# A change to a kernel

A Trainium2 kernel in Tile for eight cores. Each change is traced through the code before it is run; then its result is given, and at the end why.

## The inputs

From the reference program:

~~~python
kernel_name = 'mk_metaformer_d1_conv_nhwc256_f90abe'
~~~

The reference program's inputs, by name, type and shape, before any split over the cores:

~~~text
x: bfloat16 [4, 64, 64, 256]
L0_conv_kernel: bfloat16 [3, 3, 256, 256]
L0_conv_bias: bfloat16 [256]
L0_conv_offset_kernel: bfloat16 [3, 3, 256, 27]
L0_conv_offset_bias: bfloat16 [27]
L0_ffn_router_w: bfloat16 [8, 256]
L0_ffn_w1: bfloat16 [8, 256, 256]
L0_ffn_b1: bfloat16 [8, 256]
L0_ffn_w2: bfloat16 [8, 256, 256]
L0_ffn_b2: bfloat16 [8, 256]
~~~

## The kernel

This version passes the check below.

~~~python
import numpy as np
import concourse.bass as bass
from concourse import mybir
from concourse.libnrt import PhysicalAddress, get_dma_mask_from_physical, logical_to_physical_core_id
from concourse.masks import make_identity
F32 = mybir.dt.float32
BF16 = mybir.dt.bfloat16
FP16 = mybir.dt.float16
I32 = mybir.dt.int32
I16 = mybir.dt.int16
ALU = mybir.AluOpType
ACT = mybir.ActivationFunctionType
AX = mybir.AxisListType
NG = 16
NE = 8
Y_LIM = 4.5
X_LIM = 5.5
def input_shard_spec():
    return {"x": (("core_a", "core_b"), None, None, None)}
def _tables():
    p = np.arange(128)
    c4, r = (p % 64) % 4, p // 64
    k = np.arange(9)
    base = np.zeros((128, 2, 9), np.float32)
    base[:, 0, :] = (r - 0.5)[:, None] + (k // 3 - 1)[None, :]
    base[:, 1, :] = (c4 - 1.5)[:, None] + (k % 3 - 1)[None, :]
    wc = np.zeros((128, 2), np.float32)
    wc[:, 0] = (p % 40) // 4 - 4.5
    wc[:, 1] = 4 * (p // 40) + p % 4 - 5.5
    msk = np.ones((2, 128, 20), np.float32)
    msk[0, :, 0:2] = 0.0
    msk[1, :, 18:20] = 0.0
    org = np.zeros((2, 128, 2, 16), np.float32)
    for hh in range(2):
        org[hh, :, 0, :] = 32 * hh + 2 * np.arange(16)[None, :]
        org[hh, :, 1, :] = (4 * ((p % 64) // 4))[:, None]
    return base, wc, msk, org
def kernel(tc, ins, outs):
    nc = tc.nc
    V, S, T, G, SP = nc.vector, nc.scalar, nc.tensor, nc.gpsimd, nc.sync
    x, out = ins["x"], outs[0]
    pid = nc.partition_id()
    h = pid % 2
    base_np, wc_np, msk_np, org_np = _tables()
    base_d = nc.inline_tensor(base_np, name="t_base")
    wc_d = nc.inline_tensor(wc_np, name="t_wc")
    msk_d = nc.inline_tensor(msk_np, name="t_msk")
    org_d = nc.inline_tensor(org_np, name="t_org")
    from contextlib import ExitStack
    with ExitStack() as st:
        cp = st.enter_context(tc.tile_pool(name="const", bufs=1))
        sp = st.enter_context(tc.tile_pool(name="small", bufs=2))
        dp = st.enter_context(tc.tile_pool(name="dram", bufs=1, space=bass.MemoryType.DRAM))
        pp = st.enter_context(tc.tile_pool(name="psum", bufs=1, space=bass.MemoryType.PSUM))
        wp = st.enter_context(tc.tile_pool(name="work", bufs=2))
        xpad = dp.tile([18, 40, 4, 256], BF16, name="xpad")
        co = dp.tile([NG, 3, 128, 9], FP16, name="co")
        cbd = dp.tile([4, NE * 512], BF16, name="cbd")
        xfull = dp.tile([4096, 256], BF16, name="xfull")
        X = cp.tile([128, 20, 256], BF16, name="X")
        xf = x[0]
        def rows(r0, n):
            return xf[bass.ds(r0, n), :, :].rearrange("(i r) c d -> (r c) i d", r=2)
        SP.dma_start(out=X[:, 0:2, :], in_=rows(28 * h, 4))
        SP.dma_start(out=X[:, 2:6, :], in_=rows(32 * h, 8))
        SP.dma_start(out=X[:, 6:10, :], in_=rows(32 * h + 8, 8))
        SP.dma_start(out=X[:, 10:14, :], in_=rows(32 * h + 16, 8))
        SP.dma_start(out=X[:, 14:18, :], in_=rows(32 * h + 24, 8))
        SP.dma_start(out=X[:, 18:20, :], in_=rows(28 * h + 32, 4))
        msk = cp.tile([128, 20], F32, name="msk")
        S.dma_start(out=msk[:], in_=msk_d[bass.ds(h, 1), :, :].rearrange("o p i -> (o p) i"))
        Wof = cp.tile([128, 18, 27], BF16, name="Wof")
        S.dma_start(out=Wof[:], in_=ins["L0_conv_offset_kernel"].rearrange("a b (h p) f -> p (a b h) f", p=128))
        ob = cp.tile([1, 27], BF16, name="ob")
        S.dma_start(out=ob[:], in_=ins["L0_conv_offset_bias"].rearrange("(o f) -> o f", o=1))
        base = cp.tile([128, 2, 9], F32, name="base")
        S.dma_start(out=base[:], in_=base_d[:, :, :])
        wcs = cp.tile([128, 2], F32, name="wcs")
        S.dma_start(out=wcs[:], in_=wc_d[:, :])
        cb_ = cp.tile([128, 256], BF16, name="cb_")
        S.dma_start(out=cb_[:], in_=ins["L0_conv_bias"].rearrange("(o f) -> o f", o=1).broadcast_to([128, 256]))
        b1r = cp.tile([16, 128], BF16, name="b1r")
        S.dma_start(out=b1r[:], in_=ins["L0_ffn_b1"].rearrange("e (h p) -> (e h) p", p=128))
        b2 = cp.tile([8, 256], BF16, name="b2")
        S.dma_start(out=b2[:], in_=ins["L0_ffn_b2"][:, :])
        rwr = cp.tile([8, 256], BF16, name="rwr")
        S.dma_start(out=rwr[:], in_=ins["L0_ffn_router_w"][:, :])
        ident = cp.tile([128, 128], BF16, name="ident")
        make_identity(nc, ident[:])
        ones = cp.tile([1, 128], BF16, name="ones")
        V.memset(ones[:], 1.0)
        onec = cp.tile([128, 1], BF16, name="onec")
        V.memset(onec[:], 1.0)
        zer = cp.tile([40, 4 * 256], BF16, name="zer")
        V.memset(zer[:], 0.0)
        G.dma_start(out=xpad[0].rearrange("r c d -> r (c d)"), in_=zer[:])
        G.dma_start(out=xpad[17].rearrange("r c d -> r (c d)"), in_=zer[:])
        nwc = cp.tile([128, 2], F32, name="nwc")
        Wc = cp.tile([128, 18, 256], BF16, name="Wc")
        w1 = cp.tile([128, NE, 2, 256], BF16, name="w1")
        w2 = cp.tile([128, NE, 2, 256], BF16, name="w2")
        b1 = cp.tile([128, 16], F32, name="b1")
        rw = cp.tile([128, 2, 8], BF16, name="rw")
        mhalf = cp.tile([128, 8], F32, name="mhalf")
        V.memset(mhalf[:], -0.5)
        def rsqrt_pool(var, n, eps, y):
            ve = sp.tile([128, n], F32, name=f"ve{n}")
            G.tensor_scalar(ve[:], var, eps, None, ALU.add)
            G.tensor_tensor(y, ve[:], mhalf[:, 0:n], ALU.pow)
        def rsqrt(var, n, eps, y):
            ve = sp.tile([128, n], F32, name=f"rs_ve{n}")
            V.tensor_scalar(ve[:], var, eps, None, ALU.add)
            ii = sp.tile([128, n], I32, name=f"rs_i{n}")
            V.tensor_scalar(ii[:], ve[:].bitcast(I32), 1, None, ALU.logical_shift_right)
            V.tensor_scalar(y.bitcast(I32), ii[:], -1.0, float(0x5F3759DF), ALU.mult, ALU.add)
            t = sp.tile([128, n], F32, name=f"rs_t{n}")
            for _ in range(3):
                V.tensor_tensor(t[:], y, y, ALU.mult)
                V.scalar_tensor_tensor(t[:], t[:], -0.5, ve[:], ALU.mult, ALU.mult)
                V.scalar_tensor_tensor(y, t[:], 1.5, y, ALU.add, ALU.mult)
        def layer_norm_tiles(src, dst, n, eps, mask):
            mv = sp.tile([128, n, 2], F32, name=f"mv{n}")
            for i in range(n):
                bs = sp.tile([128, 6], F32, name="bs")
                V.bn_stats(bs[:], src[:, i, :])
                V.bn_aggr(mv[:, i, :], bs[:])
            rstd = sp.tile([128, n], F32, name=f"rstd{n}")
            rsqrt(mv[:, :, 1], n, eps, rstd[:])
            if mask is not None:
                V.tensor_tensor(rstd[:], rstd[:], mask, ALU.mult)
            for i in range(n):
                V.tensor_scalar(dst[:, i, :], src[:, i, :], mv[:, i, 0:1], rstd[:, i:i + 1], ALU.subtract, ALU.mult)
        p1 = tc.tile_pool(name="p1", bufs=1)
        p1s = p1.__enter__()
        xnT = p1s.tile([128, 3, 2, 36, 64], BF16, name="xnT")
        G.memset(xnT[:, 0, :, :, 0:1], 0.0)
        G.memset(xnT[:, 2, :, :, 63:64], 0.0)
        cot = cp.tile([128, NG, 3, 9], FP16, name="cot")
        far = cp.tile([128, 4, 2], F32, name="far")
        xns, pos = {}, {}
        TS = [(0, 5), (5, 10), (10, 15), (15, 20)]
        GS = [(0, 2), (2, 7), (7, 12), (12, 16)]
        mvs, rss, nms = {}, {}, {}
        def a_st(ch):
            t0, t1 = TS[ch]
            n = t1 - t0
            mv = mvs[ch] = sp.tile([128, n, 2], F32, name="mvA")
            bs = sp.tile([128, n, 6], F32, name="bsA")
            for i in range(n):
                V.bn_stats(bs[:, i, :], X[:, t0 + i, :])
            for i in range(n):
                V.bn_aggr(mv[:, i, :], bs[:, i, :])
            rs = rss[ch] = sp.tile([128, n], F32, name="rsA")
            rsqrt_pool(mv[:, :, 1], n, 1e-6, rs[:])
            G.tensor_tensor(rs[:], rs[:], msk[:, t0:t1], ALU.mult)
        def a_xn(ch):
            t0, t1 = TS[ch]
            n, mv, rs = t1 - t0, mvs[ch], rss[ch]
            xn = xns[ch] = p1s.tile([128, n, 256], BF16, name="xn", tag="xn", bufs=4)
            nv = n if ch == 0 else 3
            if nv < n:
                nm = sp.tile([128, n], F32, name="nmA")
                V.scalar_tensor_tensor(nm[:], mv[:, :, 0], -1.0, rs[:], ALU.mult, ALU.mult)
            for i in range(nv):
                V.tensor_scalar(xn[:, i, :], X[:, t0 + i, :], mv[:, i, 0:1], rs[:, i:i + 1], ALU.subtract, ALU.mult)
            for i in range(nv, n):
                S.activation(xn[:, i, :], X[:, t0 + i, :], ACT.Identity, bias=nm[:, i:i + 1], scale=rs[:, i:i + 1])
        def a_xs(ch):
            for i in range(*TS[ch]):
                SP.dma_start(out=xpad[1:17, 2 * i].rearrange("q c d -> q (c d)"), in_=xns[ch][0:64, i - TS[ch][0], :])
        def a_xw(ch):
            for i in range(*TS[ch]):
                G.dma_start(out=xpad[1:17, 2 * i + 1].rearrange("q c d -> q (c d)"), in_=xns[ch][64:128, i - TS[ch][0], :])
        def a_rows(ch):
            tiles = [i for i in range(*TS[ch]) if 1 <= i <= 18]
            return tiles, 2 * tiles[0] - 2, 2 * tiles[-1]
        def a_tp(ch):
            xn = xns[ch]
            tiles, ro, re = a_rows(ch)
            for hh in range(2):
                pt = pp.tile([128, len(tiles), 128], BF16, name="pt", tag="cv", bufs=2)
                for m, i in enumerate(tiles):
                    T.transpose(pt[:, m, :], xn[:, i - TS[ch][0], 128 * hh:128 * hh + 128], ident[:])
                S.copy(xnT[:, 1, hh, ro:re, :], pt[:].rearrange("p n (r c) -> p (n r) c", r=2))
        def a_sh(ch):
            _, ro, re = a_rows(ch)
            for hh in range(2):
                src = xnT[:, 1, hh, ro:re, :]
                V.tensor_copy(xnT[:, 0, hh, ro:re, 1:64], src[:, :, 0:63])
                V.tensor_copy(xnT[:, 2, hh, ro:re, 0:63], src[:, :, 1:64])
        def a_off(ch):
            g0, g1 = GS[ch]
            po = pos[ch] = pp.tile([128, g1 - g0, 27], F32, name="po", tag="ph2", bufs=2)
            for g in range(g0, g1):
                T.matmul(po[:, g - g0, :], lhsT=ones[:], rhs=ob[:], start=True, stop=False)
                n = 0
                for k in range(9):
                    for hh in range(2):
                        n += 1
                        r0 = 2 * g + k // 3 + 1
                        T.matmul(po[:, g - g0, :], lhsT=xnT[:, k % 3, hh, r0:r0 + 2, :], rhs=Wof[:, 2 * k + hh, :],
                                 start=False, stop=(n == 18))
        def a_co(ch):
            g0, g1 = GS[ch]
            m, po = g1 - g0, pos[ch]
            th = sp.tile([128, m, 9], F32, name=f"th{m}")
            S.activation(th[:], po[:, :, 18:27], ACT.Tanh, scale=0.5)
            V.tensor_tensor(cot[:, g0:g1, 0:2, :], po[:, :, 0:18].rearrange("p g (k a) -> p g a k", a=2),
                            base[:].rearrange("p (o a) k -> p o a k", o=1).broadcast_to([128, m, 2, 9]), ALU.add)
            V.tensor_scalar(cot[:, g0:g1, 2, :], th[:], 0.5, 0.5, ALU.mult, ALU.add)
            SP.dma_start(out=co[g0:g1].rearrange("g a p k -> p (g a) k"), in_=cot[:, g0:g1].rearrange("p g a k -> p (g a) k"))
            ab = sp.tile([128, m, 2, 9], FP16, name=f"ab{m}")
            V.tensor_scalar(ab[:].bitcast(I16), cot[:, g0:g1, 0:2, :].bitcast(I16), 0x7FFF, None, ALU.bitwise_and)
            V.tensor_reduce(far[:, ch, :], ab[:].rearrange("p g a k -> p a g k"), axis=AX.XY, op=ALU.max)
        Ss, wins, cobs = {}, {}, {}
        def fetch(g):
            cob = cobs[g] = wp.tile([128, 3, 1152], FP16, name="cob", bufs=5)
            SP.dma_start(out=cob[0:120].rearrange("p a t -> p (a t)"), in_=bass.AP(co.tensor, co[g].offset, [[0, 120], [1, 3456]]))
            win = wins[g] = wp.tile([120, 16, 256], BF16, name="win", bufs=4)
            for d in range(3):
                SP.dma_start(out=win[40 * d:40 * d + 40],
                             in_=xpad[d:d + 16, 2 * g:2 * g + 10].rearrange("q r c d -> (r c) q d"))
        def weights_y(g, M=G):
            cob = cobs[g][0:120]
            V.tensor_scalar(cob[:, 0], cob[:, 0, :], wcs[0:120, 0:1], None, ALU.subtract)
            V.tensor_scalar(cob[:, 0].bitcast(I16), cob[:, 0].bitcast(I16), 0x7FFF, None, ALU.bitwise_and)
            V.tensor_scalar(cob[:, 0], cob[:, 0], 1.0, 1.0, ALU.min, ALU.subtract)
            M.tensor_tensor(cob[:, 0], cob[:, 0], cob[:, 2], ALU.mult)
        def weights_xa(g):
            cob = cobs[g][0:120]
            S.activation(cob[:, 1], cob[:, 1], ACT.Abs, bias=nwc[0:120, 1:2])
        def weights_xb(g):
            cob = cobs[g][0:120]
            V.tensor_scalar(cob[:, 1], cob[:, 1], 1.0, 1.0, ALU.min, ALU.subtract)
        def weights2(g):
            cob = cobs[g][0:120]
            V.tensor_tensor(cob[:, 1], cob[:, 1], cob[:, 0], ALU.mult)
            Ss[g] = cob[:, 1].rearrange("p (r j c k) -> p r j c k", r=2, j=16, c=4)
        bils = {}
        def hats(g, fill=lambda: None):
            win, Sv = wins[g], Ss[g]
            bil = bils[g] = wp.tile([128, 2, 9, 128], BF16, name="bil", bufs=2)
            j0 = 0
            for nj in (6, 5, 5):
                for hh in range(2):
                    ph = pp.tile([128, 512], F32, name="ph", bufs=4)
                    ov = ph[:, 0:72 * nj].rearrange("p (k r j c) -> p r j c k", k=9, r=2, j=nj)
                    for jj in range(nj):
                        T.matmul(ov[:, :, jj], lhsT=win[:, j0 + jj, 128 * hh:128 * hh + 128],
                                 rhs=Sv[:, :, j0 + jj], start=True, stop=True)
                    bo = bil[:, hh].rearrange("p k (r q) -> p (k r) q", r=2)[:, :, 4 * j0:4 * (j0 + nj)]
                    src = ph[:, 0:72 * nj].rearrange("p (k q) -> p k q", q=4 * nj)
                    if hh == 1 and j0 < 11:
                        V.tensor_copy(bo, src)
                    else:
                        S.copy(bo, src)
                    if hh == 1 and j0 < 11:
                        fill()
                j0 += nj
        def far_samples():
            with tc.tile_pool(name="slow", bufs=1) as fp, tc.tile_pool(name="slow2", bufs=2) as f2:
                org = fp.tile([128, 2, 16], F32, name="org")
                SP.dma_start(out=org[:], in_=org_d[bass.ds(h, 1)].rearrange("o p a g -> (o p) a g"))
                with tc.For_i(0, 16, 1) as it:
                    xi = f2.tile([128, 2, 256], BF16, name="xi")
                    SP.dma_start(out=xi[:], in_=xf[bass.ds(it * 4, 4), :, :].rearrange("(i r) c d -> (r c) i d", r=2))
                    xo = f2.tile([128, 2, 256], BF16, name="xo")
                    layer_norm_tiles(xi, xo, 2, 1e-6, None)
                    SP.dma_start(out=xfull[bass.ds(it * 256, 256), :].rearrange("(i p) d -> p i d", p=128), in_=xo[:])
                shp = [128, 16, 9]
                ft = lambda nm: fp.tile(shp, F32, name=nm)
                W, inw, pos = [[None] * 2, [None] * 2], [[None] * 2, [None] * 2], [[None] * 2, [None] * 2]
                for a, (sh, lo, hi) in enumerate(((0.5, -4.0, 5.0), (1.5, -4.0, 7.0))):
                    u, f0, tmp = ft(f"u{a}"), ft(f"f{a}"), ft(f"tmp{a}")
                    V.tensor_scalar(u[:], cot[:, :, a, :], 100.0, -100.0, ALU.min, ALU.max)
                    V.tensor_scalar(u[:], u[:], sh, None, ALU.add)
                    V.tensor_scalar(f0[:], u[:], -0.5, None, ALU.add)
                    V.tensor_scalar(f0[:], f0[:], 12582912.0, None, ALU.add)
                    V.tensor_scalar(f0[:], f0[:], -12582912.0, None, ALU.add)
                    for c in range(2):
                        if c:
                            V.tensor_scalar(f0[:], f0[:], 1.0, None, ALU.add)
                        w, iw, ps = ft(f"w{a}{c}"), ft(f"iw{a}{c}"), ft(f"ps{a}{c}")
                        V.tensor_tensor(w[:], u[:], f0[:], ALU.subtract)
                        V.tensor_scalar(tmp[:], w[:], -1.0, None, ALU.mult)
                        V.tensor_tensor(w[:], w[:], tmp[:], ALU.max)
                        V.tensor_scalar(w[:], w[:], -1.0, 1.0, ALU.mult, ALU.add)
                        V.tensor_scalar(w[:], w[:], 0.0, None, ALU.max)
                        V.tensor_scalar(iw[:], f0[:], lo, None, ALU.is_ge)
                        V.tensor_scalar(tmp[:], f0[:], hi, None, ALU.is_le)
                        V.tensor_tensor(iw[:], iw[:], tmp[:], ALU.mult)
                        V.tensor_tensor(ps[:], f0[:], org[:, a, :].rearrange("p (g o) -> p g o", o=1).broadcast_to(shp), ALU.add)
                        V.tensor_scalar(tmp[:], ps[:], 0.0, None, ALU.is_ge)
                        V.tensor_tensor(w[:], w[:], tmp[:], ALU.mult)
                        V.tensor_scalar(tmp[:], ps[:], 63.0, None, ALU.is_le)
                        V.tensor_tensor(w[:], w[:], tmp[:], ALU.mult)
                        V.tensor_scalar(ps[:], ps[:], 0.0, 63.0, ALU.max, ALU.min)
                        W[a][c], inw[a][c], pos[a][c] = w, iw, ps
                wt = fp.tile([128, 16, 36], F32, name="wt")
                ix = fp.tile([128, 16, 36], I32, name="ix")
                tq = ft("tq")
                for cy in range(2):
                    for cx in range(2):
                        sl = slice(9 * (2 * cy + cx), 9 * (2 * cy + cx) + 9)
                        V.tensor_tensor(tq[:], inw[0][cy][:], inw[1][cx][:], ALU.mult)
                        V.tensor_scalar(tq[:], tq[:], -1.0, 1.0, ALU.mult, ALU.add)
                        V.tensor_tensor(tq[:], tq[:], W[0][cy][:], ALU.mult)
                        V.tensor_tensor(tq[:], tq[:], W[1][cx][:], ALU.mult)
                        V.tensor_tensor(wt[:, :, sl], tq[:], cot[:, :, 2, :], ALU.mult)
                        V.scalar_tensor_tensor(tq[:], pos[0][cy][:], 64.0, pos[1][cx][:], ALU.mult, ALU.add)
                        V.tensor_copy(ix[:, :, sl], tq[:])
                with tc.For_i(0, 16, 1) as it:
                    wg = f2.tile([128, 36], F32, name="wg")
                    V.tensor_copy(wg[:], wt[:, bass.ds(it, 1), :].rearrange("p o q -> p (o q)"))
                    ig = f2.tile([128, 36], I32, name="ig")
                    V.tensor_copy(ig[:], ix[:, bass.ds(it, 1), :].rearrange("p o q -> p (o q)"))
                    pc = pp.tile([128, 256], F32, name="pcs", tag="ph2", bufs=2)
                    for k in range(9):
                        acc = None
                        for c in range(4):
                            q = 9 * c + k
                            gt = f2.tile([128, 256], BF16, name="gt")
                            G.indirect_dma_start(out=gt[:], out_offset=None, in_=xfull[:, :],
                                                 in_offset=bass.IndirectOffsetOnAxis(ap=ig[:, q:q + 1], axis=0))
                            na = f2.tile([128, 256], F32 if c < 3 else BF16, name="ac" if c < 3 else "acb")
                            if c == 0:
                                V.tensor_scalar(na[:], gt[:], wg[:, q:q + 1], None, ALU.mult)
                            else:
                                V.scalar_tensor_tensor(na[:], gt[:], wg[:, q:q + 1], acc[:], ALU.mult, ALU.add)
                            acc = na
                        ptf = pp.tile([128, 2, 128], BF16, name="ptf", tag="ph", bufs=4)
                        for hh in range(2):
                            T.transpose(ptf[:, hh, :], acc[:, 128 * hh:128 * hh + 128], ident[:])
                        sm = f2.tile([128, 2, 128], BF16, name="sm")
                        V.tensor_copy(sm[:], ptf[:])
                        for hh in range(2):
                            T.matmul(pc[:], lhsT=sm[:, hh, :], rhs=Wc[:, 2 * k + hh, :],
                                     start=(k == 0 and hh == 0), stop=(k == 8 and hh == 1))
                    xg = X[:, bass.ds(it + 2, 1), :].rearrange("p o d -> p (o d)")
                    V.tensor_tensor(xg, xg, pc[:], ALU.add)
        ms = st.enter_context(tc.manual_schedule())
        for k in range(3):
            SP.dma_start(out=Wc[:, 6 * k:6 * k + 6, :], in_=ins["L0_conv_kernel"][k].rearrange("b (h p) f -> p (b h) f", p=128))
        a_st(0)
        a_st(1)
        a_xn(0)
        a_xs(0)
        a_xw(0)
        a_tp(0)
        a_st(2)
        a_xn(1)
        a_xs(1)
        a_xw(1)
        a_tp(1)
        a_sh(0)
        a_off(0)
        a_st(3)
        a_xn(2)
        a_tp(2)
        a_co(0)
        fetch(0)
        fetch(1)
        a_xw(2)
        a_sh(1)
        a_off(1)
        G.tensor_scalar(nwc[:], wcs[:], -1.0, None, ALU.mult)
        a_xn(3)
        a_xw(3)
        a_tp(3)
        a_sh(2)
        a_off(2)
        a_sh(3)
        a_off(3)
        a_co(1)
        fetch(2)
        weights_xa(0)
        weights_y(0, V)
        weights_xb(0)
        weights2(0)
        a_co(2)
        a_co(3)
        fm = sp.tile([128, 2], F32, name="fm")
        V.tensor_reduce(fm[:], far[:].rearrange("p c a -> p a c"), axis=AX.X, op=ALU.max)
        fy = sp.tile([128, 1], F32, name="fy")
        V.tensor_scalar(fy[:], fm[:, 0:1], X_LIM - Y_LIM, None, ALU.add)
        fb = sp.tile([128, 1], BF16, name="fb")
        V.tensor_tensor(fy[:], fy[:], fm[:, 1:2], ALU.max)
        V.tensor_scalar(fb[:], fy[:], X_LIM, None, ALU.is_gt)
        hats(0)
        pf = pp.tile([1, 256], F32, name="pf", tag="cv", bufs=2)
        T.matmul(pf[:, 0:1], lhsT=onec[:], rhs=fb[:], start=True, stop=True)
        fi = sp.tile([1, 1], I32, name="fi")
        V.tensor_copy(fi[:], pf[:, 0:1])
        pt = pp.tile([128, 3, 16], BF16, name="ptb", tag="cv", bufs=2)
        T.transpose(pt[:, 0, 0:16], b1r[:], ident[0:16, 0:16])
        T.transpose(pt[:, 1, 0:8], rwr[:, 0:128], ident[0:8, 0:8])
        T.transpose(pt[:, 2, 0:8], rwr[:, 128:256], ident[0:8, 0:8])
        V.tensor_copy(b1[:], pt[:, 0, :])
        V.tensor_copy(rw[:], pt[:, 1:3, 0:8])
        state, toks = {}, {}
        def conv(g, part):
            if part == 0:
                pcs[g] = pp.tile([128, 256], F32, name="pc", tag="cv", bufs=2)
            for n in (range(10) if part == 0 else range(10, 18)):
                T.matmul(pcs[g][:], lhsT=bils[g][:, n % 2, n // 2, :], rhs=Wc[:, n, :], start=(n == 0), stop=(n == 17))
        pcs = {}
        conv(0, 0)
        conv(0, 1)
        weights_xa(1)
        weights_y(1, V)
        weights_xb(1)
        weights2(1)
        weights_xa(2)
        weights_y(2)
        weights_xb(2)
        fetch(3)
        a_xs(2)
        a_xs(3)
        p1.__exit__(None, None, None)
        flag = nc.values_load(fi[0:1, 0:1], min_val=0, max_val=128)
        with tc.If(flag > 0):
            far_samples()
        mp = st.enter_context(tc.tile_pool(name="moe", bufs=2))
        O = [cp.tile([128, 4, 256], BF16, name=f"O{b}") for b in range(4)]
        EV = dp.tile([NG * 8, 128, 256], BF16, name="EV")
        def begin(b):
            state[b] = dict(
                tokT=mp.tile([128, 2, 512], BF16, name="tokT", bufs=3),
                lg=sp.tile([128, 4, 8], F32, name="lg"),
                basef=mp.tile([128, 4, 256], F32, name="basef", bufs=3))
        xbs = {}
        def residual(g):
            xbs[g] = wp.tile([128, 256], F32, name="xb", bufs=3)
            G.tensor_tensor(xbs[g][:], X[:, g + 2, :], cb_[:], ALU.add)
        def ln2(g):
            pc = pcs[g]
            t = wp.tile([128, 256], F32, name="t", bufs=3)
            V.tensor_tensor(t[:], pc[:], xbs[g][:], ALU.add)
            bs = sp.tile([128, 6], F32, name="bs2")
            mv = sp.tile([128, 2], F32, name="mv2")
            V.bn_stats(bs[:], t[:])
            V.bn_aggr(mv[:], bs[:])
            rstd = sp.tile([128, 1], F32, name="rstdB", bufs=3)
            nm = sp.tile([128, 1], F32, name="nm2", bufs=3)
            nmm = sp.tile([128, 1], F32, name="nmm2")
            G.tensor_scalar(nmm[:], mv[:, 0:1], -1.0, None, ALU.mult)
            rsqrt_pool(mv[:, 1:2], 1, 1e-5, rstd[:])
            G.tensor_tensor(nm[:], nmm[:], rstd[:], ALU.mult)
            lns[g] = t, nm, rstd
        lns = {}
        def ln2b(g):
            t, nm, rstd = lns[g]
            tok = toks[g] = wp.tile([128, 256], BF16, name="tok")
            S.activation(tok[:], t[:], ACT.Identity, bias=nm[:], scale=rstd[:])
            G.tensor_tensor(state[g // 4]["basef"][:, g % 4, :], t[:], tok[:], ALU.add)
        def tr(g):
            s, gb, tok = state[g // 4], g % 4, toks[g]
            pt = pp.tile([128, 2, 128], BF16, name="pt2", tag="cv", bufs=2)
            for hh in range(2):
                T.transpose(pt[:, hh, :], tok[:, 128 * hh:128 * hh + 128], ident[:])
            S.copy(s["tokT"][:, :, 128 * gb:128 * gb + 128], pt[:])
        def logits(g):
            s, gb = state[g // 4], g % 4
            pl = pp.tile([128, 8], F32, name="pl", tag="cv", bufs=2)
            for hh in range(2):
                T.matmul(pl[:], lhsT=s["tokT"][:, hh, 128 * gb:128 * gb + 128], rhs=rw[:, hh, :], start=(hh == 0), stop=(hh == 1))
            V.tensor_copy(s["lg"][:, gb, :], pl[:])
        def router(b):
            s = state[b]
            lg = s["lg"]
            bc = lambda ap: ap.broadcast_to([128, 4, 8])
            m8 = sp.tile([128, 4, 8], F32, name="m8")
            for i in range(4):
                V.max(m8[:, i, :], lg[:, i, :])
            d = sp.tile([128, 4, 8], F32, name="d")
            V.tensor_tensor(d[:], lg[:], bc(m8[:, :, 0:1]), ALU.subtract)
            mk = sp.tile([128, 4, 8], F32, name="mk")
            V.tensor_tensor(mk[:], lg[:], bc(m8[:, :, 1:2]), ALU.is_ge)
            th = sp.tile([128, 4, 8], F32, name="th2")
            S.activation(th[:], d[:], ACT.Tanh, scale=0.5)
            den = sp.tile([128, 4, 8], F32, name="den")
            V.tensor_scalar(den[:], th[:], -1.0, 1.0, ALU.mult, ALU.add)
            V.reciprocal(den[:], den[:])
            V.scalar_tensor_tensor(d[:], th[:], 1.0, den[:], ALU.add, ALU.mult)
            em = sp.tile([128, 4, 8], F32, name="em")
            V.tensor_tensor(em[:], d[:], mk[:], ALU.mult)
            z = sp.tile([128, 4, 1], F32, name="z")
            V.tensor_reduce(z[:, :, 0], d[:], axis=AX.X, op=ALU.add)
            z2 = sp.tile([128, 4, 1], F32, name="z2")
            V.tensor_reduce(z2[:, :, 0], em[:], axis=AX.X, op=ALU.add)
            V.scalar_tensor_tensor(z[:], z[:], 1e-12, z2[:], ALU.mult, ALU.max)
            V.reciprocal(z[:], z[:])
            s["comb"] = sp.tile([128, 4, 8], BF16, name="comb")
            V.tensor_tensor(s["comb"][:], em[:], bc(z[:]), ALU.mult)
        def router2(b):
            s = state[b]
            pt = pp.tile([8, 4, 128], BF16, name="pt3", tag="cv", bufs=2)
            for i in range(4):
                T.transpose(pt[:, i, :], s["comb"][:, i, :], ident[:])
            combT = sp.tile([8, 512], BF16, name="combT")
            V.tensor_copy(combT[:], pt[:].rearrange("p a b -> p (a b)"))
            SP.dma_start(out=cbd[b].rearrange("(e t) -> e t", e=8), in_=combT[:])
            CB = mp.tile([128, NE, 512], BF16, name="CB", bufs=2)
            SP.dma_start(out=CB[:].rearrange("p e t -> p (e t)"), in_=bass.AP(cbd.tensor, cbd[b].offset, [[0, 128], [1, NE * 512]]))
            s["CB"], s["combT"] = CB, combT
        late = []
        def flush():
            while late:
                late.pop(0)()
        def moe(b):
            s = state[b]
            HS = []
            for e in range(NE):
                hs = mp.tile([128, 2, 512], BF16, name=f"HS{e}", bufs=1)
                HS.append(hs)
                for hh in range(2):
                    ph2 = pp.tile([128, 512], F32, name="ph2", bufs=2)
                    for dd in range(2):
                        T.matmul(ph2[:], lhsT=w1[:, e, dd, 128 * hh:128 * hh + 128], rhs=s["tokT"][:, dd, :], start=(dd == 0), stop=(dd == 1))
                    hg = wp.tile([128, 512], BF16, name="hg", bufs=4)
                    S.activation(hg[:], ph2[:], ACT.Gelu, bias=b1[:, 2 * e + hh:2 * e + hh + 1])
                    flush()
                    late.append(lambda hs=hs, hh=hh, hg=hg, e=e: V.tensor_tensor(hs[:, hh, :], hg[:], s["CB"][:, e, :], ALU.mult))
                    yield
            flush()
            for i in range(4):
                py = pp.tile([128, 256], F32, name="py", tag="ph2", bufs=2)
                T.matmul(py[:], lhsT=s["combT"][:, 128 * i:128 * i + 128], rhs=b2[:], start=True, stop=False)
                for e in range(NE):
                    for hh in range(2):
                        T.matmul(py[:], lhsT=HS[e][:, hh, 128 * i:128 * i + 128], rhs=w2[:, e, hh, :], start=False, stop=(e == 7 and hh == 1))
                flush()
                late.append(lambda i=i, py=py: V.tensor_tensor(O[b][:, i, :], py[:], s["basef"][:, i, :], ALU.add))
                yield
            flush()
        of = out.rearrange("a b c d -> (a b c d)").rearrange("(g p d) -> g p d", p=128, d=256)
        r0 = pid == 0
        pieces = [(0, 0, 4), (1, 0, 4), (2, 0, 4), (3, 0, 2), (3, 2, 3), (3, 3, 4)]
        with tc.collective(replica_groups=[list(range(8))], shared_outs=[EV[:]], sems=len(pieces)) as cc:
            def send(n):
                flush()
                b, i0, i1 = pieces[n]
                SP.dma_start(out=of[4 * b + i0:4 * b + i1].rearrange("g p d -> p g d"), in_=O[b][:, i0:i1, :], cond=r0)
                for arm in tc.SwitchCoreId([mybir.EngineType.Pool], n=128):
                    rank = arm.logical % 8
                    if rank == 0:
                        if n == 0:
                            cc.wait_entry_barrier(synchronizes=[EV[:]])
                        cc.wait_inc(cc.sems[n], 3 * 16 + 4 * 8, acquire=[EV[:]])
                        continue
                    dst = logical_to_physical_core_id(arm.logical - rank, arm.node_id_4)
                    pa = PhysicalAddress.from_phys(dst, node_id=arm.node_id_4)
                    g = 16 * rank + 4 * b
                    cc.remote_dma(EV[g + i0:g + i1].rearrange("g p d -> p g d"), O[b][:, i0:i1, :],
                                  remote_sem=cc.sems[n], pid=pa.pnc, routing_id=pa.rid,
                                  dma_engine_mask=get_dma_mask_from_physical(int(arm) % 128, dst))
            def collect(n):
                b, i0, i1 = pieces[n]
                sl = lambda t: t.rearrange("(r g) p d -> r g p d", r=8)[1:8, 4 * b + i0:4 * b + i1].rearrange("r g p d -> r (g p d)")
                SP.dma_start(out=sl(of), in_=sl(EV[:]), cond=r0)
            gens = []
            def fill():
                while gens:
                    try:
                        next(gens[0])
                        return
                    except StopIteration:
                        gens.pop(0)
            sends = {0: 10, 1: 14}
            collects = {0: 12, 1: 16}
            for g in range(NG + 1):
                if g + 4 < NG:
                    fetch(g + 4)
                if g == 1:
                    SP.dma_start(out=w1[:].rearrange("p e h f -> p (e h) f"), in_=ins["L0_ffn_w1"].rearrange("e (h p) f -> p (e h) f", p=128))
                if g == 3:
                    SP.dma_start(out=w2[:].rearrange("p e h f -> p (e h) f"), in_=ins["L0_ffn_w2"].rearrange("e (h p) f -> p (e h) f", p=128))
                if g % 4 == 0 and g < NG:
                    begin(g // 4)
                if 0 < g and g + 2 < NG:
                    weights2(g + 2)
                if g in (6, 10, 14):
                    gens.append(moe((g - 6) // 4))
                if g + 1 < NG:
                    hats(g + 1, fill)
                if g % 4 == 1 and g > 1:
                    router2(g // 4 - 1)
                if 0 < g and g + 3 < NG:
                    weights_y(g + 3)
                if 1 <= g:
                    ln2b(g - 1)
                if 0 < g < NG:
                    conv(g, 0)
                if g >= 1:
                    tr(g - 1)
                if 0 < g < NG:
                    conv(g, 1)
                if g < NG:
                    if g == 0:
                        residual(0)
                    ln2(g)
                    if g + 1 < NG:
                        residual(g + 1)
                if g == 0:
                    weights2(2)
                    weights_y(3)
                if g + 3 < NG:
                    weights_xa(g + 3)
                fill()
                if g >= 1:
                    logits(g - 1)
                if g + 3 < NG:
                    weights_xb(g + 3)
                fill()
                if g >= 1 and g % 4 == 0:
                    router(g // 4 - 1)
                fill()
                for n in sends:
                    if sends[n] == g:
                        send(n)
                for n in collects:
                    if collects[n] == g:
                        collect(n)
                fill()
            for _ in range(3):
                fill()
            router2(3)
            while gens:
                fill()
            gens.append(moe(3))
            fill()
            send(2)
            for _ in range(17):
                fill()
            collect(2)
            send(3)
            fill()
            send(4)
            collect(3)
            fill()
            send(5)
            collect(4)
            collect(5)
~~~

## The check

Each version is built for the chip and then run in the instruction-level simulator with its race detector on. The run must end, and the outputs must be finite and agree with the reference within bounds. A version can fail by a data race, a semaphore race, a deadlock, NaN or inf, wrong values, a read of memory that it has not written, or a refusal by the build. The simulator fills memory that was never written with NaN and refuses most reads of bytes that still belong to an earlier tile. Tile gives a tile its slot at its first write; tiles of one tag take their slots in the order in which the code first writes them, while other ready work may be reordered; a deadlock over slots is found when the kernel is built.

## Change 1, to the kernel above

~~~diff
--- before.py
+++ after.py
@@ -215,17 +215,20 @@
         Ss, wins, cobs = {}, {}, {}
         def fetch(g):
             cob = cobs[g] = wp.tile([128, 3, 1152], FP16, name="cob", bufs=5)
-            SP.dma_start(out=cob[0:120].rearrange("p a t -> p (a t)"), in_=bass.AP(co.tensor, co[g].offset, [[0, 120], [1, 3456]]))
+            SP.dma_start(out=cob[0:1].rearrange("p a t -> p (a t)"), in_=bass.AP(co.tensor, co[g].offset, [[3456, 1], [1, 3456]]))
             win = wins[g] = wp.tile([120, 16, 256], BF16, name="win", bufs=4)
             for d in range(3):
                 SP.dma_start(out=win[40 * d:40 * d + 40],
                              in_=xpad[d:d + 16, 2 * g:2 * g + 10].rearrange("q r c d -> (r c) q d"))
-        def weights_y(g, M=G):
+        def spread(g):
+            c = cobs[g]
+            G.partition_broadcast(c[0:120].rearrange("p a t -> p (a t)"), c[0:1].rearrange("p a t -> p (a t)"), channels=120)
+        def weights_y(g):
             cob = cobs[g][0:120]
             V.tensor_scalar(cob[:, 0], cob[:, 0, :], wcs[0:120, 0:1], None, ALU.subtract)
             V.tensor_scalar(cob[:, 0].bitcast(I16), cob[:, 0].bitcast(I16), 0x7FFF, None, ALU.bitwise_and)
             V.tensor_scalar(cob[:, 0], cob[:, 0], 1.0, 1.0, ALU.min, ALU.subtract)
-            M.tensor_tensor(cob[:, 0], cob[:, 0], cob[:, 2], ALU.mult)
+            V.tensor_tensor(cob[:, 0], cob[:, 0], cob[:, 2], ALU.mult)
         def weights_xa(g):
             cob = cobs[g][0:120]
             S.activation(cob[:, 1], cob[:, 1], ACT.Abs, bias=nwc[0:120, 1:2])
@@ -341,6 +344,8 @@
         ms = st.enter_context(tc.manual_schedule())
         for k in range(3):
             SP.dma_start(out=Wc[:, 6 * k:6 * k + 6, :], in_=ins["L0_conv_kernel"][k].rearrange("b (h p) f -> p (b h) f", p=128))
+        SP.dma_start(out=w1[:].rearrange("p e h f -> p (e h) f"), in_=ins["L0_ffn_w1"].rearrange("e (h p) f -> p (e h) f", p=128))
+        SP.dma_start(out=w2[:].rearrange("p e h f -> p (e h) f"), in_=ins["L0_ffn_w2"].rearrange("e (h p) f -> p (e h) f", p=128))
         a_st(0)
         a_st(1)
         a_xn(0)
@@ -360,12 +365,12 @@
         a_co(0)
         fetch(0)
         fetch(1)
-        a_xw(2)
         a_sh(1)
         a_off(1)
         G.tensor_scalar(nwc[:], wcs[:], -1.0, None, ALU.mult)
+        spread(0)
+        spread(1)
         a_xn(3)
-        a_xw(3)
         a_tp(3)
         a_sh(2)
         a_off(2)
@@ -373,8 +378,9 @@
         a_off(3)
         a_co(1)
         fetch(2)
+        spread(2)
         weights_xa(0)
-        weights_y(0, V)
+        weights_y(0)
         weights_xb(0)
         weights2(0)
         a_co(2)
@@ -407,7 +413,7 @@
         conv(0, 0)
         conv(0, 1)
         weights_xa(1)
-        weights_y(1, V)
+        weights_y(1)
         weights_xb(1)
         weights2(1)
         weights_xa(2)
@@ -416,6 +422,9 @@
         fetch(3)
         a_xs(2)
         a_xs(3)
+        a_xw(2)
+        a_xw(3)
+        spread(3)
         p1.__exit__(None, None, None)
         flag = nc.values_load(fi[0:1, 0:1], min_val=0, max_val=128)
         with tc.If(flag > 0):
@@ -571,10 +580,6 @@
             for g in range(NG + 1):
                 if g + 4 < NG:
                     fetch(g + 4)
-                if g == 1:
-                    SP.dma_start(out=w1[:].rearrange("p e h f -> p (e h) f"), in_=ins["L0_ffn_w1"].rearrange("e (h p) f -> p (e h) f", p=128))
-                if g == 3:
-                    SP.dma_start(out=w2[:].rearrange("p e h f -> p (e h) f"), in_=ins["L0_ffn_w2"].rearrange("e (h p) f -> p (e h) f", p=128))
                 if g % 4 == 0 and g < NG:
                     begin(g // 4)
                 if 0 < g and g + 2 < NG:
@@ -601,6 +606,8 @@
                     ln2(g)
                     if g + 1 < NG:
                         residual(g + 1)
+                    if g + 4 < NG:
+                        spread(g + 4)
                 if g == 0:
                     weights2(2)
                     weights_y(3)
~~~

### Trace

1. The diff, hunk by hunk.
 - `fetch`: the cob DMA fills only `cob[0:1]` (6912 B, AP `[[3456, 1], [1, 3456]]`); the three `win` DMAs are unchanged.
 - New `spread(g)`: a GpSimd `partition_broadcast` from `c[0:1]` to `c[0:120]`, `channels=120`, same tile.
 - `weights_y`: parameter `M` is gone and the product runs on VectorE.
 - `w1` and `w2` loads move from loop trips 1 and 3 to just after the `Wc` loads.
 - `a_xw(2)` and `a_xw(3)` move to after `a_xs(3)`, before `p1.__exit__`.
 - `spread(0)`, `spread(1)`, `spread(2)` and `spread(3)` are added in the prologue; `spread(g + 4)` is added inside `if g < NG`, after `residual`.
 - The calls `weights_y(0, V)` and `weights_y(1, V)` lose the argument.

2. Shape and bytes of the new fetch. `co` is `[NG, 3, 128, 9]` FP16, so one g holds 3*128*9 = 3456 contiguous elements. The destination `cob[0:1]` rearranged is `[1, 3456]`, and the source is `[1, 3456]`. Partition 0 gets exactly what it got before. Partitions 1..119 of a new cob now rest entirely on `spread`.

3. Does every cob meet its spread before its first weight read? Readers of cob g are `weights_xa`, `weights_y`, `weights_xb`, `weights2`, then `hats` through `Ss`.
 - g=0: `spread(0)` stands after the `nwc` line; `weights_xa(0)` comes after `fetch(2)` and `spread(2)`.
 - g=1, 2: `spread(1)` and `spread(2)` precede `weights_xa(1)` and `weights_xa(2)`, which follow `conv(0, 1)`.
 - g=3: `spread(3)` precedes the loop; `weights_y(3)` and `weights_xa(3)` are in trip 0, and `weights_y(3)` is under `if g == 0`.
 - g=4: `fetch(4)` and `spread(4)` in trip 0; `weights_xa(4)` and `weights_y(4)` in trip 1.
 - Middle, g=9: fetched and spread in trip 5; trip 6 calls `weights_y(9)` and `weights_xa(9)`.
 - Last, g=15: fetched and spread in trip 11, weights in trip 12. Trip 12 has g + 4 = 16, so neither call occurs.
 Every cob is fully written before use, over exactly the `[0:120]` that the readers slice.

4. Does a spread sit on a recycled slot? `cob` has `bufs=5`. Indices 0..4 fill the slots by trip 0. `fetch(5)` in trip 1 takes the slot of cob 0, whose last reader is `hats(0)` in the prologue. `fetch(9)` in trip 5 takes that of cob 4, last read by `hats(4)` in trip 3. The tile is released only after all its accessors, spread included. `fetch(5)` writes the slot first, and `spread(5)` comes later in the same trip, so the spread cannot outrun the slot grant.

5. Could the GpSimd queue block on something behind it? `spread(0)` waits for the DMA of `fetch(0)`, which needs `co[0:2]` from `a_co(0)`. That in turn needs `pos[0]` from `a_off(0)` and `tanh`, all earlier in code. The cob DMA queues on SP behind `a_xs(0)`, `a_xs(1)` and the `co` store; the xpad reads concern only the win DMAs. `fetch(1)` sits behind the win DMAs of group 0, which read rows 0..9 and so need `a_xw(0)`, before `spread(0)` on the Pool queue. `fetch(2)` sits behind win 1, rows 2..11, tiles 1..5, needing `a_xw(1)`, also earlier. The Pool work that `a_off(3)` needs, `a_st(3)`, is before `spread(0)`. No cycle appears. In the loop, `spread(g + 4)` follows `residual(g + 1)`, and `fetch(g + 4)` waits only for past hats.

6. Moved `a_xw(2)` and `a_xw(3)`: is an xpad row fetched before it is written? Group g reads rows 2g..2g+9, tiles g..g+4. `fetch(3)` reads tiles 3..7, chunks 0 and 1 (TS ends at 10). `fetch(4)` and `fetch(5)` reach tiles 8 and 9. `fetch(6)` in trip 2 first reaches tile 10, after the moved stores in code order, and Tile tracks that read-after-write on `xpad`. Rows of tiles 10..19 are read by nothing earlier. The sources `xns[2]` and `xns[3]` live in `xn` with `bufs=4`, one slot per chunk, and the stores precede `p1.__exit__`, so later pools must wait for them. Both halves of tile i still get written: `a_xs` row 2i, `a_xw` row 2i+1.

7. Early `w1` and `w2`. They are 8192 B each in the bufs=1 `const` pool and now may be live beside `p1` and the slow pools. Const with O (8.2 KB) is about 50.8 KB, `work` 87.8 KB, and `p1` is 27648 + 10240 = 37.9 KB: about 176 KB plus a few KB of `small`, against about 208 KiB usable. The later peak with `moe` (51.2 KB) already contained both weights. There is ample room. The readers are in `moe`, from trip 6, still after the loads.

8. Consecutive Pool instructions are the sharp place: the Trainium skill's GPSIMD page says a Pool instruction reading partitions that a different core wrote just before may read stale bytes. Does any Pool instruction read a spread cob? The old `M.tensor_tensor` on GpSimd is now `V.tensor_tensor`, so every reader is on VectorE, ScalarE or TensorE and has a cross-engine wait. Pool neighbours read `wcs`, `X`, `cb_` and statistics, and the next spread touches another cob. The line `V.tensor_tensor(cob[:, 0], cob[:, 0], cob[:, 2], ALU.mult)` closes this.

9. Is the broadcast itself legal? Source and destination overlap in partition 0, but the value written there equals the value read, so any order inside the instruction gives the same bytes. Both are SBUF, so the rule against GpSimd on PSUM is not met. FP16 of 3456 elements and 120 channels, which is 7.5 cores of 16 partitions, may meet a limit of this instruction; the Trainium skill does not say. This stays an open risk of a build refusal.

10. VectorE's new product: output and two inputs all start at partition 0 of the same tile, so the different-quadrant hang does not apply. Output `cob[:, 0]` is elementwise in place at equal indices. The dtype and operation match what groups 0 and 1 already did on V, so the values are unchanged. `weights2` multiplies after it, on the same engine, with Tile's dependency.

11. Weighing. The riskiest access is the in-place `partition_broadcast` over 120 partitions. Its data ordering is closed by placement before each group's first weight read. Slots, xpad coverage, queue order and space all hold. The remaining doubt is an operand rule of the broadcast, which would be a build refusal. The forecast is a pass.

Verdict before the run: it passes the check (chance of passing: 74 in 100).

### Result

The version passed the check.

## Why change 1 passed

A near version read memory that it had not written, or went out of bounds:

~~~text
concourse.bass_interp.WorkerFailure: Worker process crashed during simulation: 1 (exit code 1), 2 (exit code 1), 3 (exit code 1), 4 (exit code 1), 5 (exit code 1), 6 (exit code 1), 7 (exit code 1), 8 (exit code 1)
Worker 1 raised RuntimeError: Attempt to read data for sbuf tensor cob_705 (id: 61) accessed memory that's partially uninitialized
(The other workers' errors are in this exception's `raised`, and on stderr.)
~~~

From that version to this one:

~~~diff
--- before.py
+++ after.py
@@ -379,4 +379,5 @@
         a_co(1)
         fetch(2)
+        spread(2)
         weights_xa(0)
         weights_y(0)
@@ -420,5 +421,4 @@
         weights_xb(2)
         fetch(3)
-        spread(2)
         a_xs(2)
         a_xs(3)
~~~

The place where it could most easily break is partitions 1..119 of a new `cob`. `fetch` now fills only `cob[0:1]`, so those rows are written by `spread(g)` alone, while `weights_xa`, `weights_y` and `weights_xb` read `cobs[g][0:120]`. The rule that decides the case is the check's: memory must be written before it is read. Tile orders conflicting accesses as the code issues them and does not move a later writer in front of an earlier reader of the same bytes.

Here `spread(2)` stands straight after `fetch(2)`, before `weights_xa(2)`, so every row that is read has been filled.

The near version differs only in that call's place: after `fetch(3)`, and so after `weights_xa(2)`, `weights_y(2)` and `weights_xb(2)`. Group 2's tile is the third of five `cob` slots, first used then, so 119 of its 120 read rows had never been written. "sbuf tensor cob_705 ... partially uninitialized" fits that: partition 0 filled, the rest not. The message names no reader; it is likely the `ACT.Abs` of `weights_xa(2)` or the first subtraction of `weights_y(2)`. In the kernel before the change the `[0, 120]` step of the fetch filled all 120 rows, so no such order was needed.

The trace in hindsight. The forecast was right. Step 3 decided it: it takes groups 0 to 4, 9 and 15 and sets each `spread` before the first weight read, group 2 included. Recounted, its trips hold, as do the 6912 B of step 1, tile 10 first reached by `fetch(6)` in step 6 and the 87.8 KB and 51.2 KB of step 7. One list is incomplete: step 8's "Pool neighbours read `wcs`, `X`, `cb_` and statistics" leaves out, among others, `t` and `tok`, which `ln2b` adds on GpSimd after a loop spread, and the sources of the `a_xw` and `remote_dma` transfers; none of them is a `cob`, so its conclusion stands. Step 5's "waits only for past hats" is too narrow: `fetch(g + 4)` also waits for the stores into `co` and `xpad`, among them the moved `a_xw(2)` from `fetch(6)` on and `a_xw(3)` from `fetch(11)` on; all of them are issued before the loop, so there is still no cycle. The pass settles step 9's doubt about the build accepting 120 channels in place; a chip run of that broadcast is not run.

To carry over. When a load that filled all rows of a tile is cut to one row plus a separate broadcast, check for every group, prologue ones included, that the broadcast is issued before the first instruction that reads the other rows.
